# A change to a kernel

A Trainium2 kernel in raw Bass. Each change is traced through the code before it is run; then its result is given, and at the end why.

## The inputs

From the reference program:

~~~python
kernel_name = 'mk_flamingo_gated_d1_seqx_r4_f37d0c'
~~~

The reference program's inputs, by name, type and shape:

~~~text
x: float32 [32, 128, 256]
ctx_1024: float32 [32, 128, 256]
g_xattn: float32 [1]
g_ffn: float32 [1]
L0_xattn_w_q: float32 [256, 256]
L0_xattn_b_q: float32 [256]
L0_xattn_w_k: float32 [256, 256]
L0_xattn_b_k: float32 [256]
L0_xattn_w_v: float32 [256, 256]
L0_xattn_b_v: float32 [256]
L0_xattn_w_o: float32 [256, 256]
L0_xattn_b_o: float32 [256]
L0_ffn_W1: float32 [8, 256, 1024]
L0_ffn_b1: float32 [8, 1024]
L0_ffn_W2: float32 [8, 1024, 256]
L0_ffn_b2: float32 [8, 256]
L0_ffn_Wr: float32 [256, 8]
L0_ffn_br: float32 [8]
~~~

## The kernel

This version passes the check below. Parts that the changes do not touch are left out, as marked.

~~~python
import concourse.bass as bass
from concourse import mybir
from contextlib import ExitStack
F32 = mybir.dt.float32
F32R = mybir.dt.float32r
F16 = mybir.dt.float16
BF16 = mybir.dt.bfloat16
I32 = mybir.dt.int32
ALU = mybir.AluOpType
ACT = mybir.ActivationFunctionType
AX = mybir.AxisListType.X
ADD_ALL = bass.bass_isa.ReduceOp.add
MAX_ALL = bass.bass_isa.ReduceOp.max
P = 128
B, S, D = 32, 128, 256
T = B * S
HEADS, DK = 16, 16
KC = D // P
H = 1024
HC = H // P
E = 8
GT = 2
NG = B // GT
PAIRS = HEADS // 2
VA = DK + 1
PRODUCTS = ((0, 0), (0, 1), (1, 0), (0, 2), (2, 0), (1, 1))
STACK = len(PRODUCTS) * DK
QUADS = 4 * GT
EPS = 1e-5
MASKED = -1e30
TILE = 2 * P
REG = T + TILE
ROW = D + E + 8
MAIN_TILES = (2 * T + E * (TILE - 1)) // TILE
ALL_TILES = E * T // TILE
EARLY = 4
X_SCALE = 1024.0
OFF_BIG = 1.0e6
def padding(eng, env, experts):
    eng.wait_ge(env["pad_rows_ready"], 1)
    for e in experts:
        place = eng.value_load(env["padplace"][0:1, e:e + 1], min_val=0, max_val=E * REG)
        eng.dma_start(env["xs_dram"][bass.ds(place, TILE), :].rearrange("(h p) r -> p h r", h=2),
                      env["padrow"][:, :].unsqueeze(1).to_broadcast([P, 2, ROW])).then_inc(env["pads_in"], 16)
def load_weights(sp, wts, w_dram, e, done):
    for layer in range(2):
        sp.dma_start(wts[:, e, 4096 * layer:4096 * (layer + 1)], w_dram[e, layer]).then_inc(done, 16)
class Links:
    def __init__(self, eng, sem):
        self.eng, self.sem, self.k = eng, sem, 0
    def __call__(self, ins):
        self.k += 1
        ins.then_inc(self.sem, 1)
        self.eng.wait_ge(self.sem, self.k)
    def later(self, ins):
        self.k += 1
        ins.then_inc(self.sem, 1)
    def wait(self):
        self.eng.wait_ge(self.sem, self.k)
    def restart(self):
        if self.k:
            self.eng.sem_clear(self.sem)
        self.k = 0
def there(g):
    return 0 <= g < NG if isinstance(g, int) else True
def bass_flamingo(nc, x, ctx_in, g_xattn, g_ffn, w_q, b_q, w_k, b_k, w_v, b_v, w_o, b_o,
                  W1, b1, W2, b2, Wr, br, out):
    xs_dram = nc.dram_tensor("token_rows", [E * REG + TILE, ROW], F32, kind="Internal").ap()
    w_dram = nc.dram_tensor("split_weights", [E, 2, P, 2 * 2048], F16, kind="Internal").ap()
    with ExitStack() as stack:
        def sb(name, shape, dt=F32):
            return stack.enter_context(nc.sbuf_tensor(name, shape, dt))
        def sem(name):
            return stack.enter_context(nc.semaphore(name))
        wts = sb("wts", [P, E, 4 * 2048], F16)
        stacked = wts[:, E - 2:E, :].rearrange("p e n -> p (e n)").bitcast(BF16)
        stacked = stacked.rearrange("p (w a h t) -> p w a h t", w=2, a=2, h=HEADS)
        qst = [stacked[0:STACK, 0, i] for i in range(2)]
        kst = [stacked[0:STACK, 1, i] for i in range(2)]
        passing = wts[:, E - 4:E - 2, :].rearrange("p e n -> p (e n)")
        stage = [passing[:, 4096 * i:4096 * (i + 1)].bitcast(F32) for i in range(2)]
        split = [passing[:, 8192 + 4096 * i:8192 + 4096 * (i + 1)].rearrange("p (a n) -> p a n", a=2)
                 for i in range(2)]
        ident = sb("ident", [P, P])
        negident = sb("negident", [P, P], F32R)
        ident16 = sb("ident16", [P, P], BF16)
        mask4 = sb("mask4", [P, 4, P], BF16)
        earlier = sb("earlier", [P, P], BF16)
        ones16 = sb("ones16", [P, P], BF16)
        rank1 = sb("rank1", [P, 8])
        rank0 = sb("rank0", [P, 8])
        ones8 = sb("ones8", [P, 8])
        region0 = sb("region0", [P, 8])
        base = sb("base", [P, 8])
        mostsel = sb("mostsel", [P, GT])
        tgx = sb("tgx", [P, 1])
        tgf = sb("tgf", [P, 1])
        gates_in = sb("gates_in", [P, 2])
        power = sb("power", [P, GT])
        wscale = sb("wscale", [P, 2, 8])
        wsquares = sb("wsquares", [P, 2, 8])
        padrow = sb("padrow", [P, ROW])
        all_slots = sb("all_slots", [P, B, 8], I32)
        b1t = sb("b1t", [P, E, HC])
        gscale, hscale, yscale = sb("gscale", [P, E]), sb("hscale", [P, E]), sb("yscale", [P, E])
        small = sb("small", [P, 6, E])
        smallint = sb("smallint", [P, 3, E], I32)
        b1sq = sb("b1sq", [P, E, HC])
        padplace = sb("padplace", [1, E], I32)
        most = sb("most", [P, 2])
        mostint = sb("mostint", [P, 1], I32)
        tile_no = sb("tile_no", [1, ALL_TILES])
        past = sb("past", [1, ALL_TILES, E])
        te, ts = sb("te", [1, ALL_TILES]), sb("ts", [1, ALL_TILES])
        tile_no_int = te[:, :].bitcast(I32)
        tile_expert, tile_row = sb("tile_expert", [1, ALL_TILES], I32), sb("tile_row", [1, ALL_TILES], I32)
        numbers_made, pad_rows_ready, table_ready = sem("numbers_made"), sem("pad_rows_ready"), sem("table_ready")
        b1_sums, b1_total, most_ready, most_total = sem("b1_sums"), sem("b1_total"), sem("most_ready"), sem("most_total")
        scales_ready, weights_in, pads_in = sem("scales_ready"), sem("weights_in"), sem("pads_in")
        bank = [stack.enter_context(nc.psum_tensor(f"bank{i}", [P, 512], F32)) for i in range(8)]
        env = dict(locals())
        attention_and_routing(nc, env)
        experts(nc, env)
def attention_and_routing(nc, env):
    (x, ctx_in, g_xattn, g_ffn, w_q, b_q, w_k, b_k, w_v, b_v, w_o, b_o, W1, b1, W2, Wr, br, out,
     xs_dram, w_dram, bank, qst, kst, ident, negident, ident16, mask4, earlier, ones16, rank1,
     rank0, ones8, region0, base, mostsel, tgx, tgf, gates_in, power, wscale, wsquares, padrow,
     b1t, stage, split, all_slots, wts, tile_no_int, numbers_made, weights_in) = (env[k] for k in (
         "x", "ctx_in", "g_xattn", "g_ffn", "w_q", "b_q", "w_k", "b_k", "w_v", "b_v", "w_o", "b_o",
         "W1", "b1", "W2", "Wr", "br", "out", "xs_dram", "w_dram", "bank", "qst", "kst", "ident",
         "negident", "ident16", "mask4", "earlier", "ones16", "rank1", "rank0", "ones8", "region0",
         "base", "mostsel", "tgx", "tgf", "gates_in", "power", "wscale", "wsquares", "padrow",
         "b1t", "stage", "split", "all_slots", "wts", "tile_no_int", "numbers_made", "weights_in"))
    with ExitStack() as stack:
        def sb(name, shape, dt=F32):
            return stack.enter_context(nc.sbuf_tensor(name, shape, dt))
        def sem(name):
            return stack.enter_context(nc.semaphore(name))
        wq, wk, wv, wo = (sb(f"w{c}_sb", [P, KC, D]) for c in "qkvo")
        wr = sb("wr_sb", [P, KC, E])
        bqk = sb("bqk", [P, 2, 2])
        bv_all, bo_all = sb("bv_all", [P, D]), sb("bo_all", [P, D])
        br_all = sb("br_all", [P, E])
        xin = [sb(f"xin{i}", [P, GT, D]) for i in range(2)]
        cin = [sb(f"cin{i}", [P, GT, D]) for i in range(2)]
        xn = sb("xn", [P, GT, D])
        xT, cT = sb("xT", [P, KC, GT * P]), sb("cT", [P, KC, GT * P])
        xb = [sb(f"xb{i}", [P, GT, D]) for i in range(2)]
        queries, keys = (sb(name, [P, 3, 2, GT * P], BF16) for name in ("queries", "keys"))
        q_rest, k_rest = (sb(name, [P, 2, GT * P]) for name in ("q_rest", "k_rest"))
        va = [sb(f"va{i}", [P, GT, HEADS, VA]) for i in range(2)]
        rowmax = [sb(f"rowmax{i}", [P, 4], F32R) for i in range(2)]
        probs = [sb(f"probs{i}", [P, 4, P]) for i in range(4)]
        rden = sb("rden", [P, HEADS])
        ao = [sb(f"ao{i}", [P, HEADS, DK]) for i in range(2)]
        aoT = [sb(f"aoT{i}", [P, KC, P]) for i in range(2)]
        x2 = [sb(f"x2_{i}", [P, GT, D]) for i in range(2)]
        pay = [sb(f"pay{i}", [P, GT, ROW]) for i in range(2)]
        x2T = sb("x2T", [P, KC, GT * P])
        bn, bn1 = sb("bn", [P, GT, 6]), sb("bn1", [P, GT, 6])
        mv1, mv2 = sb("mv1", [P, GT, 2]), sb("mv2", [P, GT, 2])
        rs1, rs2 = sb("rs1", [P, GT]), sb("rs2", [P, GT])
        partsum, allsum = sb("partsum", [P, 4]), sb("allsum", [P, 2, 4])
        ebits = sb("ebits", [P, 1], I32)
        wsum, wnow = sb("wsum", [P, 2]), sb("wnow", [P, 2])
        ints = sb("ints", [P, 3, 8], I32)
        lg, mx, lgs = sb("lg", [P, GT, E]), sb("mx", [P, GT, 8]), sb("lgs", [P, GT, E])
        msk, msk16 = sb("msk", [P, GT, E]), sb("msk16", [P, GT, E], BF16)
        ex, em, esum, erec = sb("ex", [P, GT, E]), sb("em", [P, GT, E]), sb("esum", [P, GT]), sb("erec", [P, GT])
        cnt, cm, inv = sb("cnt", [P, GT, E]), sb("cm", [P, GT, E]), sb("inv", [P, GT, E])
        pos, slotf = sb("pos", [P, GT, E]), sb("slotf", [P, GT, E])
        sel = sb("sel", [P, GT, 8, E])
        slots = [sb(f"slots{i}", [P, GT, 8], I32) for i in range(2)]
        BT = bank[0]
        PJA, PJB = bank[1], bank[2]
        SB = [bank[3], bank[4]]
        TB = [bank[5], bank[6]]
        OB = bank[7]
        consts = sem("consts")
        first_params, params = sem("first_params"), sem("params")
        tanh_ready, bias_ready = sem("tanh_ready"), sem("bias_ready")
        x_loaded, c_loaded, kst_ready, qst_ready, x2_stored, scattered, w_staged, w_stored = (
            [sem(f"{name}{i}") for i in range(2)] for name in (
                "x_loaded", "c_loaded", "kst_ready", "qst_ready", "x2_stored", "scattered",
                "w_staged", "w_stored"))
        var1_ready, rstd1_ready, xn_ready = sem("var1_ready"), sem("rstd1_ready"), sem("xn_ready")
        cT_psum, cT_ready = sem("cT_psum"), sem("cT_ready")
        xT_psum, xT_ready = sem("xT_psum"), sem("xT_ready")
        k_psum, keys_ready = sem("k_psum"), sem("keys_ready")
        k_first, k_left, k_second = sem("k_first"), sem("k_left"), sem("k_second")
        q_first, q_left, q_second = sem("q_first"), sem("q_left"), sem("q_second")
        q_psum, queries_ready = sem("q_psum"), sem("queries_ready")
        v_psum, va_ready = sem("v_psum"), sem("va_ready")
        s_psum, max_ready = sem("s_psum"), sem("max_ready")
        st_psum, exp_ready, probs_ready = sem("st_psum"), sem("exp_ready"), sem("probs_ready")
        pv_psum, ao_ready = sem("pv_psum"), sem("ao_ready")
        aoT_psum, aoT_ready = sem("aoT_psum"), sem("aoT_ready")
        o_psum, x2_ready = sem("o_psum"), sem("x2_ready")
        xb_ready = sem("xb_ready")
        var2_ready, rstd2_ready, xn2_ready = sem("var2_ready"), sem("rstd2_ready"), sem("xn2_ready")
        x2T_psum, x2T_ready = sem("x2T_psum"), sem("x2T_ready")
        r_psum, logits_read, shifted_ready = sem("r_psum"), sem("logits_read"), sem("shifted_ready")
        ex_ready, pos_psum, pos_read = sem("ex_ready"), sem("pos_psum"), sem("pos_read")
        slots_ready = sem("slots_ready")
        w_sums, w_total, w_scaled = sem("w_sums"), sem("w_total"), sem("w_scaled")
        w_high, w_low = sem("w_high"), sem("w_low")
        mask_ready = sem("mask_ready")
        dve_consts, waits_taken = sem("dve_consts"), sem("waits_taken")
        dve_steps, pool_steps = sem("dve_steps"), sem("pool_steps")
        def bt_before(g, k):
            order = [(cT_ready, 1, lambda i: i + 1), (xT_ready, 1, lambda i: i + 1),
                     (x2T_ready, -1, lambda i: 2 * i + 1), (aoT_ready, -1, lambda i: 2 * i + 2),
                     (x2T_ready, -1, lambda i: 2 * i + 2), (aoT_ready, 0, lambda i: 2 * i + 1)]
            while True:
                k -= 1
                if k < 0:
                    g, k = g - 1, 5
                s, d, count = order[k]
                if there(g + d):
                    return s, count(g + d)
                if isinstance(g, int) and g < -2:
                    return None
        def free_bt(pe, g, k):
            w = bt_before(g, k)
            if w:
                pe.wait_ge(*w)
        def loop_over_groups(eng, it):
            for g in (-2, -1, 0, 1):
                it(g, g % 2, g // 2)
            with eng.Fori(0, (NG - 4) // 2) as u:
                it(u * 2 + 2, 0, u + 1)
                it(u * 2 + 3, 1, u + 1)
            for g in range(NG - 2, NG + 2):
                it(g, g % 2, g // 2)
        def arrived(eng, sems, g, par, dmas=1, ok=True):
            if ok:
                eng.wait_ge(sems[par], (g - par) * (8 * dmas) + 16 * dmas)
        def settled(eng):
            eng.sem_inc(waits_taken, 1)
        def when(eng, ok, s, value):
            if ok:
                eng.wait_ge(s, value)
        with nc.Block() as block:
            @block.sync
            def _(sp):
                def load(dst, src, done=params):
                    sp.dma_start(dst, src).then_inc(done, 16)
                def group_rows(a, g):
                    return a[bass.ds(g * (GT * P), GT * P), :].rearrange("(b p) d -> p b d", p=P)
                def it(g, par, half):
                    if there(g + 2):
                        when(sp, there(g), xn_ready, g + 1)
                        settled(sp)
                        when(sp, there(g), xb_ready, g + 1)
                        settled(sp)
                        when(sp, there(g), cT_psum, g + 1)
                        settled(sp)
                        sp.dma_start(xin[par][:, :, :], group_rows(x, g + 2)).then_inc(x_loaded[par], 16)
                        sp.dma_start(cin[par][:, :, :], group_rows(ctx_in, g + 2)).then_inc(c_loaded[par], 16)
                    if isinstance(g, int) and g == -2:
                        load(wk[:, :, :], w_k.rearrange("(k p) n -> p k n", p=P), first_params)
                        load(bqk[:, 0, :], b_q, first_params)
# ... lines 263 to 274 left out
                        load(out[T:T + P, :], padrow[:, 0:D])
                        for half in range(2):
                            at = E * REG + half * P
                            load(xs_dram[at:at + P, :], padrow[:, :])
                    if there(g):
                        when(sp, there(g - 2), w_low, (g - 1) * 4)
                        settled(sp)
                        e = half
                        if par == 0:
                            src = W1[bass.ds(e, 1), :, :].rearrange("a (k p) n -> p (a k) n", p=P)
                            dst = stage[0].rearrange("p (k n) -> p k n", k=KC)
                        else:
                            src = W2[bass.ds(e, 1), :, :].rearrange("a (k p) n -> p (a k) n", p=P)
                            dst = stage[1].rearrange("p (k n) -> p k n", k=HC)
# ... lines 289 to 302 left out
                    if there(g - 1):
# ... lines 304 to 307 left out
                        settled(sp)
                        e = half - (1 - par)
                        rows = w_dram[bass.ds(e, 1), 1 - par, :, :].rearrange("a p n -> p (a n)")
                        sp.dma_start(rows, split[1 - par].rearrange("p a n -> p (a n)")).then_inc(w_stored[1 - par], 16)
                    if isinstance(g, int) and NG - 2 <= g <= NG:
                        e = g - (NG - 2)
                        if e == 0:
                            for i in range(2):
                                arrived(sp, w_stored, 2 * (EARLY - 1) + i, i)
                                settled(sp)
                        else:
                            sp.wait_ge(weights_in, 16 * 2 * e)
                        load_weights(sp, wts, w_dram, e, weights_in)
# ... lines 321 to 331 left out
            def _(pool):
# ... lines 333 to 355 left out
                pool.iota(tile_no_int, pattern=[[1, ALL_TILES]], base=0, channel_multiplier=0
                          ).then_inc(numbers_made, 1)
                def it(g, par, half):
                    for n in range(QUADS):
                        q, pg = (QUADS - 1, g - 1) if n == 0 else (n - 1, g)
                        if n in (1, 5) and there(g - 1):
                            b = n // 4
# ... lines 363 to 409 left out
            def _(act):
                def first_part(g, g1, par, n):
                    w, dst, ps, psum, done, restacked = (
                        (1, keys, k_psum, PJB, k_first, kst_ready) if n == 1 else
                        (0, queries, q_psum, PJA, q_first, qst_ready))
                    act.wait_ge(ps, g1 + 1)
                    arrived(act, restacked, g, par, 6, there(g))
                    for odd in range(2):
                        last = act.activation(dst[:, 0, odd, :], psum[:, 256 * odd:256 * odd + 256],
                                              ACT.Identity, bias=bqk[:, w, odd:odd + 1])
                    last.then_inc(done, 1)
                def it(g, par, half):
                    g1, p1 = g + 1, 1 - par
                    for n in range(QUADS):
# ... lines 424 to 429 left out
                        if n == 1 and there(g1):
                            first_part(g, g1, par, n)
                        q, pg = (QUADS - 1, g - 1) if n == 0 else (n - 1, g)
                        if there(pg):
                            act.wait_ge(st_psum, pg * QUADS + q + 1)
                            before = there(pg - 1) if q < 4 else True
                            when(act, before, pv_psum, pg * QUADS + q - 3)
                            act.activation(probs[q % 4][:, :, :].rearrange("p a q -> p (a q)"), TB[q % 2][:, :],
                                           ACT.Exp, scale=float(DK) ** -0.5).then_inc(exp_ready, 1)
# ... lines 439 to 449 left out
                        if n in (2, 4) and there(g1):
                            dst, rest, left, done = ((keys, k_rest, k_left, k_second) if n == 2 else
                                                     (queries, q_rest, q_left, q_second))
                            act.wait_ge(left, g1 + 1)
# ... lines 454 to 459 left out
                        if n in (2, 6) and there(g - 1):
# ... lines 461 to 463 left out
                            act.activation(x2T[:, :, b * P:(b + 1) * P],
                                           BT[:, 0:D].rearrange("p (k t) -> p k t", k=KC),
                                           ACT.Copy).then_inc(x2T_ready, 1)
                        if (n == 3 and there(g - 1)) or (n == 7 and there(g)):
                            b, tg = (1, g - 1) if n == 3 else (0, g)
                            act.wait_ge(aoT_psum, tg * GT + b + 1)
                            when(act, there(tg - 1), o_psum, (tg - 1) * GT + b + 1)
# ... lines 471 to 490 left out
            def _(dve):
# ... lines 492 to 501 left out
                step.later(dve.tensor_copy(base[:, :], ints[:, 2, :]))
                step.later(dve.tensor_scalar(negident[:, :], ident[:, :], -1.0, None, ALU.mult))
                dve.tensor_copy(ident16[:, :], ident[:, :]).then_inc(dve_consts, 1)
                step.wait()
                def variance(src, bn_, mv, done):
                    step(dve.bn_stats(bn_, src))
                    step(dve.bn_aggr(mv, bn_))
                    dve.tensor_scalar_add(mv[:, 1:2], mv[:, 1:2], EPS).then_inc(done, 1)
                def rest(g1, n):
                    w, dst, left, psum, first, done = ((1, keys, k_rest, PJB, k_first, k_left) if n == 1 else
                                                       (0, queries, q_rest, PJA, q_first, q_left))
                    dve.wait_ge(first, g1 + 1)
                    when(dve, there(g1 - 1), queries_ready if w == 0 else keys_ready, g1)
                    for odd in range(2):
                        last = dve.scalar_tensor_tensor(
                            out=left[:, odd, :], in0=psum[:, 256 * odd:256 * odd + 256],
                            scalar=bqk[:, w, odd:odd + 1], in1=dst[:, 0, odd, :], op0=ALU.add, op1=ALU.subtract)
                    last.then_inc(done, 1)
                def third(g1, p1, n):
                    dst, left, second, done, restacked = (
                        (keys, k_rest, k_second, keys_ready, kst_ready) if n == 2 else
                        (queries, q_rest, q_second, queries_ready, qst_ready))
                    dve.wait_ge(second, g1 + 1)
                    arrived(dve, restacked, g1 - 1, 1 - p1, 6, there(g1 - 1))
                    dve.tensor_tensor(dst[:, 2, :, :], left[:, :, :], dst[:, 1, :, :], ALU.subtract).then_inc(done, 1)
                def normalise(g, b):
                    t = g * GT + b
                    dve.wait_ge(pv_psum, (t + 1) * 4)
                    when(dve, there(g - 1), aoT_psum, t - 1)
                    o = OB[:, 0:HEADS * VA].rearrange("p (h v) -> p h v", h=HEADS)
                    step(dve.reciprocal(rden[:, :], o[:, :, DK]))
                    dve.tensor_tensor(ao[b][:, :, :], o[:, :, 0:DK],
                                      rden[:, :].unsqueeze(2).to_broadcast([P, HEADS, DK]),
                                      ALU.mult).then_inc(ao_ready, 1)
                def residual(g, b, psum, i):
                    t = g * GT + b
                    dve.wait_ge(o_psum, t + 1)
                    dve.wait_ge(xb_ready, g + 1)
                    arrived(dve, x2_stored, g - 2, i, 1, there(g - 2))
                    dve.scalar_tensor_tensor(out=x2[i][:, b, :], in0=psum[:, 0:D], scalar=tgx[:, 0:1],
                                             in1=xb[i][:, b, :], op0=ALU.mult, op1=ALU.add).then_inc(x2_ready, 1)
                    dve.wait_ge(x2_ready, t + 1)
                    variance(x2[i][:, b, :], bn[:, b, :], mv2[:, b, :], var2_ready)
                def norm2(g, b, i):
                    dve.wait_ge(rstd2_ready, g * GT + b + 1)
                    arrived(dve, scattered, g - 2, i, 4, there(g - 2))
                    dve.tensor_scalar(pay[i][:, b, 0:D], x2[i][:, b, :], mv2[:, b, 0:1], rs2[:, b:b + 1],
                                      ALU.subtract, ALU.mult).then_inc(xn2_ready, 1)
                def over_ranks(a):
                    return a.unsqueeze(2).to_broadcast([P, GT, 8, E])
                def it(g, par, half):
                    settled(dve)
                    step.restart()
                    g1, p1 = g + 1, 1 - par
                    for n in range(QUADS):
# ... lines 557 to 570 left out
                        if there(g):
                            dve.wait_ge(s_psum, g * QUADS + n + 1)
                            when(dve, n >= 2 or there(g - 1), st_psum, g * QUADS + n - 1)
                            dve.tensor_reduce(rowmax[n % 2][:, :], SB[n % 2][:, :].rearrange("p (a k) -> p a k", a=4),
                                              AX, ALU.max).then_inc(max_ready, 1)
                        if n == 5 and there(g - 1):
# ... lines 577 to 593 left out
                        if n == 0 and there(g - 1):
# ... lines 595 to 600 left out
                            dve.wait_ge(w_scaled, g)
                            e = half - (1 - par)
                            dve.tensor_copy(wscale[:, p1, bass.ds(e, 1)], wnow[:, p1:p1 + 1])
                            step(dve.tensor_copy(wsquares[:, p1, bass.ds(e, 1)], wsum[:, p1:p1 + 1]))
# ... lines 605 to 681 left out
            def _(pe):
                pe.wait_ge(dve_consts, 1)
                def transposes(parts, done):
                    for i, (src, n) in enumerate(parts):
                        last = pe.transpose(BT[:, i * P:(i + 1) * P], src, ident[:, :])
                    last.then_inc(done, 1)
                def product(psum, lhsT, rhs):
                    for k in range(KC):
                        last = pe.matmul(psum, lhsT(k), rhs(k), start=k == 0, stop=k == KC - 1)
                    return last
                def it(g, par, half):
                    g1, p1 = g + 1, 1 - par
                    for n in range(QUADS):
                        idx = g * QUADS + n
                        odd, pairs = n % 2, range(4 * ((n % 4) // 2), 4 * ((n % 4) // 2) + 4)
                        if there(g):
                            if n == 0:
                                arrived(pe, kst_ready, g, par, 6)
                                arrived(pe, qst_ready, g, par, 6)
                            when(pe, n >= 2 or there(g - 1), max_ready, idx - 1)
                            ps = SB[n % 2]
                            tok = slice((n // 4) * P, (n // 4) * P + P)
# ... lines 704 to 743 left out
                        if n == 3 and there(g1):
# ... lines 745 to 751 left out
                            last.then_inc(q_psum, 1)
                        if there(g if n >= 1 else g - 1):
                            tg, m, i = (g, n - 1, par) if n >= 1 else (g - 1, QUADS - 1, p1)
                            odd, pairs = m % 2, range(4 * ((m % 4) // 2), 4 * ((m % 4) // 2) + 4)
                            tok = slice((m // 4) * P, (m // 4) * P + P)
                            pe.wait_ge(max_ready, tg * QUADS + m + 1)
                            when(pe, m >= 2 or there(tg - 1), exp_ready, tg * QUADS + m - 1)
                            ps = TB[m % 2]
                            for a in range(4):
                                pe.matmul(ps[:, a * P:(a + 1) * P], rowmax[m % 2][:, a:a + 1].to_broadcast([P, P]),
                                          negident[:, :], start=a == 0, stop=False)
                            for a, j in enumerate(pairs):
                                last = pe.matmul(ps[:, a * P:(a + 1) * P], kst[i][:, 2 * j + odd, tok],
                                                 qst[i][:, 2 * j + odd, tok], start=False, stop=a == 3)
                            last.then_inc(st_psum, 1)
                        if there(g if n >= 3 else g - 1):
                            tg, m, i = (g, n - 3, par) if n >= 3 else (g - 1, n + 5, p1)
                            b, odd, pairs = m // 4, m % 2, range(4 * ((m % 4) // 2), 4 * ((m % 4) // 2) + 4)
                            pe.wait_ge(probs_ready, tg * QUADS + m + 1)
                            if m == 0:
                                pe.wait_ge(va_ready, tg + 1)
                            if m % 4 == 0:
                                when(pe, b == 1 or there(tg - 1), ao_ready, tg * GT + b)
                            for a, j in enumerate(pairs):
                                h = 2 * j + odd
# ... lines 777 to 785 left out
                        if n in (2, 6) and there(g - 1):
                            b = n // 4
                            pe.wait_ge(xn2_ready, (g - 1) * GT + b + 1)
                            free_bt(pe, g, 2 if n == 2 else 4)
                            transposes([(pay[p1][:, b, k * P:(k + 1) * P], 0) for k in range(KC)], x2T_psum)
                        if (n == 3 and there(g - 1)) or (n == 7 and there(g)):
                            b, tg = (1, g - 1) if n == 3 else (0, g)
                            pe.wait_ge(ao_ready, tg * GT + b + 1)
                            free_bt(pe, g, 3 if n == 3 else 5)
                            flat = ao[b][:, :, :].rearrange("p h v -> p (h v)")
                            transposes([(flat[:, k * P:(k + 1) * P], 0) for k in range(KC)], aoT_psum)
# ... lines 797 to 833 left out
    def by_tile(a):
        return a.unsqueeze(1).to_broadcast([1, ALL_TILES, E])
# ... lines 836 to 848 left out
    one = float(1 << 23)
# ... lines 850 to 860 left out
    step(dve.tensor_scalar(small[:, 1, :].bitcast(I32), wscale[:, 1, :].bitcast(I32), -1.0, 254 * one,
                           ALU.mult, ALU.add))
    dve.tensor_tensor(yscale[:, :], small[:, 0, :], small[:, 1, :], ALU.mult).then_inc(scales_ready, 1)
def experts(nc, env):
    (out, b2, xs_dram, w_dram, bank, wts, ident, region0, base, mostsel, wscale, wsquares, padrow,
     b1t, all_slots, gscale, hscale, yscale, mostint, tile_expert, tile_row, weights_in, pads_in) = (
         env[k] for k in (
             "out", "b2", "xs_dram", "w_dram", "bank", "wts", "ident", "region0", "base", "mostsel",
             "wscale", "wsquares", "padrow", "b1t", "all_slots", "gscale", "hscale", "yscale",
             "mostint", "tile_expert", "tile_row", "weights_in", "pads_in"))
    with ExitStack() as stack:
        def sb(name, shape, dt=F32):
            return stack.enter_context(nc.sbuf_tensor(name, shape, dt))
        def sem(name):
            return stack.enter_context(nc.semaphore(name))
        b2_all = sb("b2_all", [P, E, D])
        xs = [sb(f"xs{i}", [P, 2, ROW]) for i in range(4)]
        xh = [sb(f"xh{i}", [P, 2, KC, TILE], F16) for i in range(2)]
        hf = sb("hf", [P, HC, TILE])
        hh = [sb(f"hh{i}", [P, 2, HC, TILE], F16) for i in range(2)]
        yb = [sb(f"yb{i}", [P, 2, D]) for i in range(2)]
        yg = [sb(f"yg{i}", [P, 2, D]) for i in range(2)]
        tie_idx = sb("tie_idx", [P, 8], I32)
        tie_row = sb("tie_row", [P, ROW])
        XT = bank[0]
        HB = bank[1:5]
        YB = [bank[5], bank[6]]
        b2_in, ties_in = sem("b2_in"), sem("ties_in")
        rows_placed = sem("rows_placed")
        row_in = [sem(f"row_in{i}") for i in range(4)]
        added = [sem(f"added{i}") for i in range(2)]
        xT_psum, xhi_ready, xlo_ready = sem("xT_psum"), sem("xhi_ready"), sem("xlo_ready")
        h_psum, gelu_ready, split_ready = sem("h_psum"), sem("gelu_ready"), sem("split_ready")
        y_psum, yb_ready, yg_ready = sem("y_psum"), sem("yb_ready"), sem("yg_ready")
        dve_steps, pool_steps, waits_taken = sem("dve_steps"), sem("pool_steps"), sem("waits_taken")
        def settled(eng):
            eng.sem_inc(waits_taken, 1)
        def pipeline(eng, it, lo, hi):
            def peeled(a, b):
                for i in range(a, b):
                    it(i, i % 4, lambda k, i=i: lo <= i + k < hi)
            first = -(-(lo + 1) // 4) * 4
            rounds = (hi - 3 - first) // 4
            peeled(lo - 2, first)
            with eng.Fori(0, rounds) as u:
                for m in range(4):
                    it(u * 4 + (first + m), m, lambda k: True)
            peeled(first + 4 * rounds, hi)
        def all_tiles(eng, it):
            pipeline(eng, it, 0, MAIN_TILES)
            ties = eng.value_load(mostint[0:1, 0:1], min_val=0, max_val=E)
            with eng.If(ties > 2):
                pipeline(eng, it, MAIN_TILES, ALL_TILES)
        def when(eng, ok, s, value):
            if ok:
                eng.wait_ge(s, value)
        def before(i, n):
            return i >= n if isinstance(i, int) else True
        def expert_of(eng, i):
            return eng.value_load(tile_expert[0:1, bass.ds(i, 1)], min_val=0, max_val=E - 1)
        def added_value(i):
            return i * 16 + 16
        with nc.Block() as block:
            @block.sync
            def _(sp):
                sp.wait_ge(rows_placed, 1)
                sp.wait_ge(pads_in, 16 * E)
                def it(i, m, there):
                    if there(2):
                        j = i + 2
                        when(sp, before(j, 4), added[1], added_value(i - 2))
                        settled(sp)
                        row = sp.value_load(tile_row[0:1, bass.ds(j, 1)], min_val=0, max_val=E * REG)
                        sp.dma_start(xs[(m + 2) % 4][:, :, :],
                                     xs_dram[bass.ds(row, TILE), :].rearrange("(h p) r -> p h r", h=2)
                                     ).then_inc(row_in[(m + 2) % 4], 16)
                    if isinstance(i, int) and i == -1:
                        sp.dma_start(b2_all[:, :, :].rearrange("p e d -> p (e d)"), b2.partition_broadcast(P)).then_inc(b2_in, 16)
                    if isinstance(i, int) and -1 <= i <= 1:
                        for e in {-1: (EARLY,), 0: (EARLY + 1,), 1: range(EARLY + 2, E)}[i]:
                            sp.wait_ge(weights_in, 16 * 2 * e)
                            load_weights(sp, wts, w_dram, e, weights_in)
                all_tiles(sp, it)
                sp.wait_ge(weights_in, 16 * 2 * E)
                sp.wait_ge(b2_in, 16)
            @block.gpsimd
            def _(pool):
                step = Links(pool, pool_steps)
                ties = pool.value_load(mostint[0:1, 0:1], min_val=0, max_val=E)
                with pool.If(ties > 2):
                    with pool.Fori(0, B) as t:
                        step(pool.tensor_copy(tie_idx[:, :], all_slots[:, bass.ds(t, 1), :].rearrange("p a r -> p (a r)")))
                        pool.indirect_dma_start(out=tie_row[:, :], out_offset=None, in_=xs_dram[:, :],
                                                in_offset=bass.IndirectOffsetOnAxis(ap=tie_idx[:, 0:1], axis=0)
                                                ).then_inc(ties_in, 16)
                        pool.wait_ge(ties_in, t * (16 * 7) + 16)
                        settled(pool)
                        for r in range(2, 8):
                            pool.indirect_dma_start(out=xs_dram[:, :],
                                                    out_offset=bass.IndirectOffsetOnAxis(ap=tie_idx[:, r:r + 1], axis=0),
                                                    in_=tie_row[:, :], in_offset=None, bounds_check=E * REG - 1,
                                                    oob_is_err=False).then_inc(ties_in, 16)
                        pool.wait_ge(ties_in, t * (16 * 7) + 16 * 7)
                        settled(pool)
                        step.restart()
                pool.sem_inc(rows_placed, 1)
                def it(i, m, there):
                    if there(0):
                        for half in range(2):
                            pool.wait_ge(yg_ready, i * 2 + half + 1)
                            when(pool, half == 1 or before(i, 1), added[1 - half],
                                 added_value(i if half == 1 else i - 1))
                            settled(pool)
                            numbers = xs[m][:, half, D + E:D + E + 1].bitcast(I32)
                            pool.indirect_dma_start(
                                out=out[:, :], out_offset=bass.IndirectOffsetOnAxis(ap=numbers, axis=0),
                                in_=yg[m % 2][:, half, :], in_offset=None, compute_op=ALU.add
                                ).then_inc(added[half], 16)
                def last(tiles):
                    for half in range(2):
                        pool.wait_ge(added[half], added_value(tiles - 1))
                pipeline(pool, it, 0, MAIN_TILES)
                last(MAIN_TILES)
                ties = pool.value_load(mostint[0:1, 0:1], min_val=0, max_val=E)
                with pool.If(ties > 2):
                    pipeline(pool, it, MAIN_TILES, ALL_TILES)
                    last(ALL_TILES)
            @block.scalar
            def _(act):
                def it(i, m, there):
                    if there(2):
                        act.wait_ge(xT_psum, i + 3)
                        when(act, before(i + 2, 2), h_psum, (i + 1) * 4)
                        act.activation(xh[m % 2][:, 0, :, :], XT[:, :].rearrange("p (k t) -> p k t", k=KC), ACT.Copy,
                                       scale=X_SCALE).then_inc(xhi_ready, 1)
                    if there(1):
                        e = expert_of(act, i + 1)
                        for quarter in range(4):
                            act.wait_ge(h_psum, (i + 1) * 4 + quarter + 1)
                            when(act, before(i + 1, 1), split_ready, i * 4 + quarter + 1)
                            for c in (2 * quarter, 2 * quarter + 1):
                                last = act.activation(
                                    hf[:, c, :], HB[quarter][:, c % 2 * TILE:(c % 2 + 1) * TILE],
                                    ACT.Gelu, bias=b1t[:, bass.ds(e, 1), c], scale=gscale[:, bass.ds(e, 1)])
                            last.then_inc(gelu_ready, 1)
                    if there(0):
                        e = expert_of(act, i)
                        act.wait_ge(yb_ready, i + 1)
                        when(act, before(i, 2), added[1], added_value(i - 2))
                        for half in range(2):
                            act.activation(yg[m % 2][:, half, :], yb[m % 2][:, half, :], ACT.Copy,
                                           scale=xs[m][:, half, bass.ds(e + D, 1)]).then_inc(yg_ready, 1)
                all_tiles(act, it)
            @block.vector
            def _(dve):
                step = Links(dve, dve_steps)
                def it(i, m, there):
                    if there(2):
                        dve.wait_ge(xhi_ready, i + 3)
                        dve.scalar_tensor_tensor(out=xh[m % 2][:, 1, :, :].rearrange("p k t -> p (k t)"),
                                                 in0=XT[:, :], scalar=X_SCALE,
                                                 in1=xh[m % 2][:, 0, :, :].rearrange("p k t -> p (k t)"),
                                                 op0=ALU.mult, op1=ALU.subtract).then_inc(xlo_ready, 1)
                    if there(1):
                        e = expert_of(dve, i + 1)
                        b = (m + 1) % 2
                        for quarter in range(4):
                            c = slice(2 * quarter, 2 * quarter + 2)
                            dve.wait_ge(gelu_ready, (i + 1) * 4 + quarter + 1)
                            when(dve, quarter == 0 and before(i + 1, 2), y_psum, i)
                            high = hh[b][:, 0, c, :].rearrange("p c t -> p (c t)")
                            full = hf[:, c, :].rearrange("p c t -> p (c t)")
                            step(dve.tensor_scalar(high, full, hscale[:, bass.ds(e, 1)], None, ALU.mult))
                            dve.scalar_tensor_tensor(out=hh[b][:, 1, c, :].rearrange("p c t -> p (c t)"), in0=full,
                                                     scalar=hscale[:, bass.ds(e, 1)], in1=high,
                                                     op0=ALU.mult, op1=ALU.subtract).then_inc(split_ready, 1)
                    if there(0):
                        e = expert_of(dve, i)
                        if isinstance(i, int) and i == 0:
                            dve.wait_ge(b2_in, 16)
                        dve.wait_ge(y_psum, i + 1)
                        when(dve, before(i, 2), yg_ready, (i - 1) * 2)
                        dve.scalar_tensor_tensor(out=yb[m % 2][:, :, :],
                                                 in0=YB[m % 2][:, :].rearrange("p (h d) -> p h d", h=2),
                                                 scalar=yscale[:, bass.ds(e, 1)],
                                                 in1=b2_all[:, bass.ds(e, 1), :].to_broadcast([P, 2, D]),
                                                 op0=ALU.mult, op1=ALU.add).then_inc(yb_ready, 1)
                    settled(dve)
                    step.restart()
                settled(dve)
                step.restart()
                all_tiles(dve, it)
            @block.tensor
            def _(pe):
                expert = {}
                def it(i, m, there):
                    if there(0):
                        expert[0] = expert[1] if m > 0 and not isinstance(i, int) else expert_of(pe, i)
                    if there(1):
                        expert[1] = expert_of(pe, i + 1)
                    if there(2):
                        pe.wait_ge(row_in[(m + 2) % 4], row_value(i + 2, (m + 2) % 4))
                        when(pe, before(i + 2, 1), xlo_ready, i + 2)
                        for k in range(KC):
                            for half in range(2):
                                at = k * TILE + half * P
                                last = pe.transpose(XT[:, at:at + P], xs[(m + 2) % 4][:, half, k * P:(k + 1) * P],
                                                    ident[:, :])
                        last.then_inc(xT_psum, 1)
                    if there(1):
                        b = (m + 1) % 2
                        terms = [(wp, xp, k) for wp, xp in ((0, 0), (0, 1), (1, 0)) for k in range(KC)]
                        pe.wait_ge(xlo_ready, i + 2)
                        pe.wait_ge(weights_in, expert[1] * (16 * 2) + 16 * 2)
                        settled(pe)
                        for c in range(HC):
                            when(pe, c % 2 == 0 and before(i + 1, 1), gelu_ready, i * 4 + c // 2 + 1)
                            for q, (wp, xp, k) in enumerate(terms):
                                at = wp * 2048 + k * H + c * P
                                last = pe.matmul(HB[c // 2][:, c % 2 * TILE:(c % 2 + 1) * TILE],
                                                 wts[:, bass.ds(expert[1], 1), at:at + P], xh[b][:, xp, k, :],
                                                 start=q == 0, stop=q == 5)
                            if c % 2 == 1:
                                last.then_inc(h_psum, 1)
                    if there(0):
                        b = m % 2
                        when(pe, before(i, 2), yb_ready, i - 1)
                        terms = [(hp, wp, c) for quarter in range(4) for hp, wp in ((0, 0), (1, 0), (0, 1))
                                 for c in (2 * quarter, 2 * quarter + 1)]
                        for half in range(2):
                            for q, (hp, wp, c) in enumerate(terms):
                                if half == 0 and q % 6 == 0:
                                    pe.wait_ge(split_ready, i * 4 + q // 6 + 1)
                                at = 4096 + wp * 2048 + c * D
                                last = pe.matmul(YB[b][:, half * D:(half + 1) * D],
                                                 hh[b][:, hp, c, half * P:(half + 1) * P],
                                                 wts[:, bass.ds(expert[0], 1), at:at + D], start=q == 0, stop=q == 23)
                        last.then_inc(y_psum, 1)
                def row_value(i, m):
                    return (i - m) * 4 + 16
                all_tiles(pe, it)
def kernel(**inputs):
# ... lines 1103 to 1106 left out
    order = np.arange(D).reshape(PAIRS, 2, DK).transpose(1, 2, 0).reshape(D)
    def w(name):
        return a["L0_xattn_w_" + name].T
    def bias(name):
        return a["L0_xattn_b_" + name]
# ... lines 1112 to 1124 left out
    aps = [nc.dram_tensor(f"in_{k}", v.shape, mybir.dt.from_np(v.dtype), kind="ExternalInput").ap()
           for k, v in arrays.items()]
    out = nc.dram_tensor("out_rows", [T + P, D], F32, kind="ExternalOutput").ap()
# ... lines 1128 to 1131 left out
~~~

## The check

Each version is built for the chip and then run in the instruction-level simulator with its race detector on. The run must end, and the outputs must be finite and agree with the reference within bounds. A version can fail by a data race, a semaphore race, a deadlock, NaN or inf, wrong values, a read of memory that it has not written, or a refusal by the build. The simulator fills memory that was never written with NaN and refuses most reads of bytes that still belong to an earlier tile.

## Change 1, to the kernel above

~~~diff
--- before.py
+++ after.py
@@ -968,8 +968,9 @@
                     if there(0):
                         for half in range(2):
                             pool.wait_ge(yg_ready, i * 2 + half + 1)
-                            when(pool, half == 1 or before(i, 1), added[1 - half],
-                                 added_value(i if half == 1 else i - 1))
+                            if half == 0 and before(i, 1):
+                                pool.wait_ge(added[0], added_value(i - 1))
+                                pool.wait_ge(added[1], added_value(i - 1))
                             settled(pool)
                             numbers = xs[m][:, half, D + E:D + E + 1].bitcast(I32)
                             pool.indirect_dma_start(
~~~

### Trace

1. The diff has one hunk, in `it` of the expert phase's `@block.gpsimd`.
 - Removed: a `when` run for each half, waiting on `added[1 - half]` with value `added_value(i if half == 1 else i - 1)`.
 - Added: for half 0 only, and only when `before(i, 1)`, waits on both `added[0]` and `added[1]` at `added_value(i - 1)`.
 - Touched: semaphores `added[0]` and `added[1]`, and through them the order of the two accumulating indirect DMAs into `out`, which read `yg[m % 2]` and `xs[m]`. No buffer, shape or bank changes.

2. The old chain, with `added_value(i) = 16*i + 16`.
 - Tile 0: half 0 has no wait; half 1 waits `added[0] >= 16`.
 - Tile 1: half 0 waits `added[1] >= 16`; half 1 waits `added[0] >= 32`.
 - Tile 20: half 0 waits `added[1] >= 320`; half 1 waits `added[0] >= 336`.
 At most one scatter was in flight, so `added[1]` at tile i also covered half 0 of tile i.

3. The new chain.
 - Tile 0: no waits on `added`; both scatters are issued after `yg_ready` 1 and 2.
 - Tile 1: half 0 waits `added[0] >= 16` and `added[1] >= 16`; half 1 waits only `yg_ready >= 4`.
 - Tile 20: half 0 waits 320 on each.
 - Tile 38, the last main one (`MAIN_TILES` is 10232 // 256 = 39): half 0 waits 608 on each, and `last(39)` waits 624 on each.
 Halves 0 and 1 of one tile are now in flight together.

4. Can different increments meet one wait? Each semaphore has one DMA per tile, and the next tile's half 0 waits for both before either semaphore gets a further DMA. Value 16*i + 16 is reached only when that tile's DMA on that semaphore has finished. The two waits in half 0 close this question. Nor do they deadlock: both wait on DMAs already issued.

5. Do other engines lean on the removed link? ACT, under `there(0)`, has `when(act, before(i, 2), added[1], added_value(i - 2))` and then writes `yg[m % 2][:, half, :]` for halves 0 and 1. The older reader of `yg[m % 2][:, 0, :]` is the half-0 scatter of tile i-2, which signals `added[0]`. At i = 2, ACT waits `added[1] >= 16`, completion of tile 0's half 1, and overwrites `yg[0][:, 0, :]`. Tile 0's half-0 scatter is no longer finished before that increment.

6. Does another path order that read before ACT's write? ACT also waits `yb_ready >= 3`. DVE reaches it through `y_psum` and `yg_ready >= 2`, and PE through `yb_ready`, `split_ready` and `weights_in`. For i = 2 the load of row 2 was issued at i = 0 with no `added` wait, since `before(2, 4)` is false. None of these carries `added[0] >= 16`. Pool does wait for it at tile 1, but tile 1's scatter signals `added` at 32, which ACT does not need at i = 2. The path is open.

7. Could issue order on the Pool queue stand in? The Trainium skill's page on DMA says that completion is not FIFO per issuing engine and that two DMAs through the same engine are not ordered; the completion semaphore is the ordering. Half 1 reaching 16 therefore proves nothing about half 0. The WAR on `yg[0][:, 0, :]` is a data race.

8. The same for `xs`: SP waits `when(sp, before(j, 4), added[1], added_value(i - 2))` and then loads `xs[(m + 2) % 4]`, the slot of tile i-2. At i = 2 (j = 4) it overwrites `xs[0]` after `added[1] >= 16`, while tile 0's half-0 scatter takes its offsets from `xs[0][:, 0, D + E]`. `added[0]` does not appear here. This is a second unordered pair.

9. Do the halves themselves overlap in `out`? `padding` broadcasts one `padrow` over both halves, and SP writes the same `padrow` to the two halves at `E * REG`. Where both halves hold padding at one partition, they carry the same row number, hence both accumulate into one DRAM row. The Trainium skill warns that an accumulate beside another access of the same bytes needs a wait on the earlier DMA. The lines that fill the number in `padrow` are left out, but the shared row follows from the broadcast. Real tokens of one tile belong to one expert, so their rows appear to be distinct.

10. Weighing: values would probably stay right, since padding lands in spare rows past T and the scatters usually end in time. The missing order between the half-0 scatter and the rewriting of `yg` at i = 2, though, is present on every schedule, with `xs` and the shared pad row of `out` beside it. The forecast is a report of a data race.

Verdict before the run: it fails with a data race (chance of passing: 8 in 100).

### Result

The version failed with a data race.

~~~text
RaceCondition: Single-core race (core 0)
READ(out_rows) without proper synchronization with prior op WRITE(out_rows) that updates added0 to 256, but this READ only waited on added0 >= 240. Both are SDMA packets (numbered per (queue, engine) ring, over the whole run, in the order their producers registered them): prior is packet #94 on SWDGE queue 0 (qPoolDynamic) engine 0; current is packet #95 on SWDGE queue 0 (qPoolDynamic) engine 0: same ring (engine 0), but no packet from #94 up to (not including) #95 carries DMB, and a bit on the later packet itself orders nothing before it. Remedy: DMB on the earlier packet (or one between them [cut]
Prior Instruction I-4840 :  PL DMACopy out=[dt.float32@out_rows_set:[[256, 4224], [1, 256]]] in=[dt.float32@yg1_set:[[512, 128], [1, 256]], dt.int32@xs3_set+264:[[544, 128], [1, 1]], R[Pool_last_index_4838]] queue=qPoolDynamic mode=Copy oob_is_err=True cce_op=AluOpType.add single_packet=False ant_dge_precooked=False  update:S[added0]+=16
Current Instruction I-4847 :  PL DMACopy out=[dt.float32@out_rows_set:[[256, 4224], [1, 256]]] in=[dt.float32@yg1_set+256:[[512, 128], [1, 256]], dt.int32@xs3_set+536:[[544, 128], [1, 1]], R[Pool_last_index_4845]] queue=qPoolDynamic mode=Copy oob_is_err=True cce_op=AluOpType.add single_packet=False ant_dge_precooked=False  update:S[added1]+=16
~~~

## Trying a fix

Step 9 found it: half 0's accumulate, taking `added0` to 256, is tile 15; half 1 waited only for 240, and shared padding rows likely collide in `out_rows`. Padding needs no sum: bounding the scatter at `T - 1` drops it and keeps both halves in flight.

~~~diff
--- before.py
+++ after.py
@@ -976,5 +976,6 @@
                             pool.indirect_dma_start(
                                 out=out[:, :], out_offset=bass.IndirectOffsetOnAxis(ap=numbers, axis=0),
-                                in_=yg[m % 2][:, half, :], in_offset=None, compute_op=ALU.add
+                                in_=yg[m % 2][:, half, :], in_offset=None, compute_op=ALU.add,
+                                bounds_check=T - 1, oob_is_err=False
                                 ).then_inc(added[half], 16)
                 def last(tiles):
~~~

Real rows of one tile are distinct and lie below `T`, so the halves no longer meet in `out`; the next tile still waits for both. Rows past `T` keep their initial load. The risks are the left-out padding numbers, which must be at least `T`, and DMAs whose rows are all dropped, which must still add 16. Reads of `yg` rest on ring order, as in the tiles before 15. A pass is likely. Chance of passing: 80 in 100.

The patched version passed the check.

The pass bears out that the colliding rows were at `T` or beyond: the added bound drops only those, and the report is gone. It was not run on a chip. The fault is cured with no added wait, so both halves stay in flight; only the sums into the spare rows are given up. That padding numbers start at `T` was a guess at left-out lines.

## Why change 1 failed

An accumulate reads its destination and writes it back later; the Trainium skill's DMA page says that another access of the same bytes in between can lose a write, and asks for a wait on the earlier semaphore. A shared ring gives no such order, since a read after an earlier write is not ordered there. Before the change, half 1's wait on `added[0]` supplied it. The hazard is real on a chip, in the spare rows that the bound drops.

The trace in hindsight. Step 9 held the reported pair, but step 10 ranked another fault first. Step 7 is false: "Half 1 reaching 16 therefore proves nothing about half 0", and with it the conclusion that the pair on `yg` "is a data race". The DMA page says that SWDGE posts +1 from all 16 engines, each strongly ordered after that engine's earlier writes, and within one ring a later packet's write comes after an earlier packet's read. So `added[1] >= 16` covers half 0's reads of `yg`; its offsets in `xs` are needed earlier still, when the Q7 cores write its descriptors. Step 5's "is no longer finished before that increment", step 6's "The path is open", step 8's "second unordered pair" and step 10's "present on every schedule" fall likewise: the first run reached tile 15 without reporting either pair, and the patched version passed with those waits unchanged. Step 9's row numbers rested on left-out lines; the passing bound at `T - 1` supports them.

To carry over. When a wait between accumulating scatters into one DRAM tensor is removed, check whether the two index lists can share a row, padding rows included. For buffer reuse behind them, check what the later SWDGE semaphore on the same queue already guarantees about reads.
